# A change to a kernel

A Trainium2 kernel in raw Bass. Each change is traced through the code before it is run; then its result is given, and at the end why.

## The inputs

The reference program's inputs, by name, type and shape:

~~~text
x: float32 [8, 64, 512]
ctx_1024: float32 [8, 256, 256]
L0_xattn_Wq: float32 [512, 2048]
L0_xattn_Wk: float32 [256, 2048]
L0_xattn_Wv: float32 [256, 2048]
L0_xattn_Wo: float32 [2048, 512]
L0_xattn_gq: float32 [128]
L0_xattn_gk: float32 [128]
L0_attn_q_w: float32 [2048, 512]
L0_attn_q_b: float32 [2048]
L0_attn_k_w: float32 [2048, 512]
L0_attn_k_b: float32 [2048]
L0_attn_v_w: float32 [2048, 512]
L0_attn_v_b: float32 [2048]
L0_attn_a_w: float32 [16, 512]
L0_attn_a_b: float32 [16]
L0_attn_b_w: float32 [16, 512]
L0_attn_b_b: float32 [16]
L0_attn_og_w: float32 [2048, 512]
L0_attn_o_w: float32 [512, 2048]
L0_attn_o_b: float32 [512]
L0_ffn_gate_w: float32 [32, 512]
L0_ffn_w1: float32 [32, 512, 352]
L0_ffn_w2: float32 [32, 352, 512]
L0_ffn_w3: float32 [32, 512, 352]
L0_ffn_sw1: float32 [512, 704]
L0_ffn_sw2: float32 [704, 512]
L0_ffn_sw3: float32 [512, 704]
~~~

## The kernel

This version passes the check below. Parts that the changes do not touch are left out, as marked.

~~~python
from contextlib import ExitStack
import concourse.bass as bass
from concourse import mybir
ALU = mybir.AluOpType
ACT = mybir.ActivationFunctionType
AX = mybir.AxisListType
F32 = mybir.dt.float32
F32R = mybir.dt.float32r
I32 = mybir.dt.int32
P = 128
LN_EPS = 1e-5
RMS_EPS = 1e-5
L2_EPS = 1e-12
TOP_K = 6
def perceiver_block(nc, x_in, ctx_in, ctxT_in, Wq, Wk, WkT, Wv, Wo, gq, gk,
                    qwT, q_b, kwT, k_b, vwT, v_b, bwT, b_b, ogwT, owT, o_b,
                    gwT, w1, w2, w3, out):
    T, D = x_in.shape
    NKV, C = ctx_in.shape
    INNER = Wq.shape[1]
    H = INNER // P
    B = 8
    SQ = T // B
    SKV = NKV // B
    TT, DC, CC, KT = T // P, D // P, C // P, NKV // P
    KPB = SKV // P
# ... lines 27 to 31 left out
    with stack:
        def sem(name):
            return stack.enter_context(nc.semaphore(name))
        def sbuf(where, name, shape, dt=F32):
            return where.enter_context(nc.sbuf_tensor(name, shape, dt))
        ps = stack.enter_context(nc.psum_tensor("ps", [P, 8, 512], F32))
# ... lines 38 to 42 left out
        ones = sbuf(stack, "ones", [P, P])
# ... lines 44 to 68 left out
        rkB = sbuf(xat, "rkB", [P, B, SKV])
        sc = sbuf(xat, "sc", [P, B, SKV])
        pT = sbuf(xat, "pT", [P, B, KPB, P])
        u_h = sbuf(xat, "u_h", [P, CC, B, 2, SQ], F32R)
        u_l = sbuf(xat, "u_l", [P, CC, B, 2, SQ], F32R)
        wv_h = sbuf(xat, "wv_h", [P, CC, 2 * P], F32R)
        wv_l = sbuf(xat, "wv_l", [P, CC, 2 * P], F32R)
        sq = sbuf(xat, "sq", [P, B, 2, SQ])
        qn = sbuf(xat, "qn", [P, 2, T])
        kT = sbuf(xat, "kT", [P, 2, NKV])
        rkT = sbuf(xat, "rkT", [2 * KT, P])
        eps_k = sbuf(xat, "eps_k", [P, 1])
        ctx = sbuf(xat, "ctx", [P, KT, C])
# ... lines 82 to 91 left out
        rms = sbuf(xat, "rms", [P, B + 2 * KT])
        rqk = sbuf(xat, "rqk", [P, B + 2 * KT])
        rq = rqk[:, 0:B]
        nmx = sbuf(xat, "nmx", [P, 2, B])
        sm = sbuf(xat, "sm", [P, B])
        rsm = sbuf(xat, "rsm", [P, B])
# ... lines 98 to 120 left out
        at = sbuf(lin, "at", [P, 2, T])
# ... lines 122 to 129 left out
        E = gwT.shape[1]
# ... lines 131 to 170 left out
        before = sbuf(moe, "before", [P, TT + 1, E])
# ... lines 172 to 207 left out
        rk_dram = nc.dram_tensor("rk_scratch", [H * KT, P], F32)
# ... lines 209 to 214 left out
        k_ps, kT_ready, ksq_ready = sem("k_ps"), sem("kT_ready"), sem("ksq_ready")
# ... lines 216 to 228 left out
        q_ps, sq_ready, ss_ps, qn_ready = sem("q_ps"), sem("sq_ready"), sem("ss_ps"), sem("qn_ready")
# ... lines 230 to 343 left out
        def xo_pe_half(e, i, half):
            e.wait_ge(wo_ready, i * 2 + 2)
            e.wait_ge(ao_split, i * 2 + 2)
            for t in (2 * half, 2 * half + 1):
                if t < 2:
                    e.wait_ge(kT_ready, (i + 2) * NK + (2 + t + 1))
# ... lines 350 to 449 left out
        Q4 = P // 4
        kvb = lambda b: slice(b * SKV, (b + 1) * SKV)
        hcol = lambda k: slice(k * P, (k + 1) * P)
        NK = 8
        KB = (6, 7, 0, 1, 4, 5, 6, 7)
        SSB = 4
        RS4 = float(P) ** -0.25
        def ksq(n):
            c, k = n // 2, n % 2
            if k == 1:
                return ksq_1[:, c * G4:(c + 1) * G4].rearrange("p (a n) -> p a n", a=2)
            return ksq_0[c // 2][:, 2 * (c % 2):2 * (c % 2) + 2, :]
# ... lines 462 to 466 left out
        def xa_act_wk(e, p):
            e.wait_ge(wk_in, p * 16 + 16)
            if not isinstance(p, int) or p > 0:
                e.wait_ge(k_ps, p * NK)
            e.activation(wk_h[:, :, :], wk_raw[:, :, :], ACT.Copy).then_inc(wk_hi_s, 1)
        def xa_act_ksq(e, p, n):
            c, k = n // 2, n % 2
            e.wait_ge(kT_ready, p * NK + (n + 1))
            e.activation(ksq(n), kT[:, k, c * G4:(c + 1) * G4].rearrange("p (a n) -> p a n", a=2), ACT.Square,
                         scale=RS4).then_inc(ksq_ready, 1)
        def xa_dve_kT(e, p, n):
            e.wait_ge(k_ps, p * NK + (n + 1))
            e.tensor_copy(kT[:, n % 2, n // 2 * G4:(n // 2 + 1) * G4], ps[:, KB[n], :]).then_inc(kT_ready, 1)
        def xa_dve_rkT(e, p, bank):
            e.wait_ge(rkT_ps, p + 1)
            e.tensor_copy(rkT[:, :], ps[0:2 * KT, bank, 0:P]).then_inc(rkT_ready, 1)
# ... lines 483 to 487 left out
        def xa_act_sq(e, p, k):
            e.wait_ge(q_ps, p * 2 + (k + 1))
            e.activation(sq[:, :, k, :], ps[:, 2 + k, :].rearrange("p (b q) -> p b q", b=B), ACT.Square,
# ... lines 491 to 507 left out
            e.wait_ge(u_ps, i * 4 + (j + 1))
            e.activation(u_h[:, :, 2 * j:2 * j + 2, :, :].rearrange("p c b k q -> p c (b k q)"),
                         ps[:, 4 + j % 2, :].rearrange("p (c n) -> p c n", c=CC), ACT.Copy).then_inc(u_hi_s, 1)
        def xa_pool_wq(e, p):
            e.wait_ge(wq_hi_s, p + 1)
            e.tensor_tensor(wq_l[:, :, :], wq_raw[:, :, :], wq_h[:, :, :], ALU.subtract).then_inc(wq_ready, 1)
        def xa_wk_low(e, p):
            e.wait_ge(wk_hi_s, p + 1)
            e.tensor_tensor(wk_l[:, :, :], wk_raw[:, :, :], wk_h[:, :, :], ALU.subtract).then_inc(wk_ready, 1)
        def xa_pool_wv(e, i):
            e.wait_ge(wv_hi_s, i + 1)
            e.tensor_tensor(wv_l[:, :, :], wv_raw[:, :, :], wv_h[:, :, :], ALU.subtract).then_inc(wv_ready, 1)
        def xa_dve_scores(e, i, j):
            bb = slice(2 * j, 2 * j + 2)
            e.wait_ge(s_ps, i * 4 + (j + 1))
            if isinstance(i, int) and i == 0:
                e.wait_ge(rkB_first, 32)
            else:
                e.wait_ge(rkB_in[j], i * 32)
            e.tensor_tensor(sc[:, bb, :], ps[:, SB[j], :].rearrange("p (b n) -> p b n", b=2), rkB[:, bb, :],
                            ALU.mult).then_inc(s_ready, 1)
            e.wait_ge(s_ready, i * 4 + (j + 1))
            e.tensor_reduce(nmx[:, 0, bb], sc[:, bb, :], AX.X, ALU.max, negate=True).then_inc(soft_step, 1)
            e.wait_ge(soft_step, i * SOFT + MAX_AT[j])
            e.tensor_tensor(nmx[:, 1, bb], nmx[:, 0, bb], rq[:, bb], ALU.mult).then_inc(nmx_ready, 1)
        def xa_dve_norm(e, i, j):
            bb = slice(2 * j, 2 * j + 2)
            e.wait_ge(p_ready, i * 4 + (j + 1))
            e.reciprocal(rsm[:, bb], sm[:, bb]).then_inc(soft_step, 1)
            e.wait_ge(soft_step, i * SOFT + SUM_AT[j])
            e.tensor_tensor(sc[:, bb, :], sc[:, bb, :], rsm[:, bb].unsqueeze(2).to_broadcast([P, 2, SKV]),
                            ALU.mult).then_inc(pn_ready, 1)
        def xa_act_first_rms(e):
            e.wait_ge(first_ss, 1)
            e.activation(rms[:, B:], ps[:, SSB, B:B + 2 * KT], ACT.Sqrt, bias=eps_k[:, 0:1]).then_inc(first_ss, 1)
        def xa_dve_first_rk(e):
            e.wait_ge(first_ss, 2)
            e.reciprocal(rqk[:, B:], rms[:, B:]).then_inc(first_ss, 1)
        def xa_act_first_rms_q(e):
            e.wait_ge(ss_ps, 1)
            e.activation(rms[:, 0:B], ps[:, SSB, 0:B], ACT.Sqrt, bias=eps_k[:, 0:1]).then_inc(rms_ready, 1)
        def xa_dve_first_rq(e):
            e.wait_ge(rms_ready, 1)
            e.reciprocal(rq, rms[:, 0:B]).then_inc(soft_step, 1)
        def xa_act_rms(e, p):
            e.wait_ge(ss_ps, p + 1)
            e.activation(rms[:, :], ps[:, SSB, 0:B + 2 * KT], ACT.Sqrt, bias=eps_k[:, 0:1]).then_inc(rms_ready, 1)
        def xa_dve_rq(e, p):
            e.wait_ge(rms_ready, p + 1)
            e.reciprocal(rqk[:, :], rms[:, :]).then_inc(soft_step, 1)
        def xa_dve_u(e, i, j):
            e.wait_ge(u_hi_s, i * 4 + (j + 1))
            r = lambda a: a[:, :, 2 * j:2 * j + 2, :, :].rearrange("p c b k q -> p c (b k q)")
            e.tensor_tensor(r(u_l), ps[:, 4 + j % 2, :].rearrange("p (c n) -> p c n", c=CC), r(u_h),
                            ALU.subtract).then_inc(u_ready, 1)
        def xa_pe_q(e, p, k):
            e.wait_ge(wq_ready, p + 1)
            for c in range(DC):
                m = mm3(ps[:, 2 + k, :], wq_h[:, c, hcol(k)], wq_l[:, c, hcol(k)], xT_hi[:, c, :], xT_lo[:, c, :],
                        c == 0, c == DC - 1)
            m.then_inc(q_ps, 1)
        def xa_pe_key(e, p, n):
            c, k = n // 2, n % 2
            tk = slice(c * G4, (c + 1) * G4)
            for a in range(CC):
                m = mm3(ps[:, KB[n], :], wk_h[:, a, hcol(k)], wk_l[:, a, hcol(k)], cT_h[:, a, tk], cT_l[:, a, tk],
                        a == 0, a == CC - 1)
            m.then_inc(k_ps, 1)
        def xa_pe_keys(e, i):
            p = i + 1
            e.wait_ge(wk_ready, p + 1)
            for n in range(NK):
                if n < 2 and isinstance(i, int) and i == 0:
                    e.wait_ge(rkT_ready, 1)
                elif n < 2:
                    e.wait_ge(ao_split, i * 2)
                elif n < 6:
                    e.wait_ge(s_ready, i * 4 + (n - 1))
                else:
                    e.wait_ge(kT_ready, p * NK + (n - 5))
# ... lines 588 to 611 stand in the diff
                e.wait_ge(first_ss, 3)
            else:
                e.wait_ge(soft_step, p * SOFT + 1)
            e.transpose(ps[0:2 * KT, bank, 0:P], rqk[:, B:B + 2 * KT], ident[:, :]).then_inc(rkT_ps, 1)
        def xa_pe_scores(e, i, j):
            if j == 0:
                e.wait_ge(qn_ready, i * 2 + 2)
            for n, b in enumerate((2 * j, 2 * j + 1)):
                for k in range(2):
                    m = e.matmul(ps[k * SQ:(k + 1) * SQ, SB[j], n * SKV:(n + 1) * SKV], qn[:, k, b * SQ:(b + 1) * SQ],
                                 kT[:, k, kvb(b)], start=True, stop=True)
            m.then_inc(s_ps, 1)
        def xa_pe_pT(e, i, j):
            e.wait_ge(pn_ready, i * 4 + (j + 1))
            if j >= 2:
                e.wait_ge(pT_ready, i * 4 + (j - 1))
            for n, b in enumerate((2 * j, 2 * j + 1)):
                for t in range(KPB):
                    at = (n * KPB + t) * P
                    m = e.transpose(ps[:, 6 + j % 2, at:at + P], sc[:, b, t * P:(t + 1) * P], ident[:, :])
            m.then_inc(pT_ps, 1)
        def xa_pe_u(e, i, j):
            e.wait_ge(pT_ready, i * 4 + (j + 1))
            if j < 2:
                e.wait_ge(s_ready, i * 4 + (j + 3))
            else:
                e.wait_ge(u_ready, i * 4 + (j - 1))
            for c in range(CC):
                for n, b in enumerate((2 * j, 2 * j + 1)):
                    at = (c * 2 + n) * P
                    for t in range(KPB):
                        m = e.matmul(ps[:, 4 + j % 2, at:at + P], ctx[:, b * KPB + t, hcol(c)], pT[:, b, t, :],
                                     start=t == 0, stop=t == KPB - 1)
            m.then_inc(u_ps, 1)
        def xa_pe_ao(e, i):
            e.wait_ge(wv_ready, i + 1)
            e.wait_ge(u_ready, i * 4 + 4)
            for k in range(2):
                for c in range(CC):
                    m = mm3(ps[:, 6 + k, :], wv_h[:, c, hcol(k)], wv_l[:, c, hcol(k)],
                            u_h[:, c, :, k, :], u_l[:, c, :, k, :], c == 0, c == CC - 1)
                m.then_inc(ao_ps, 1)
        def xa_pe_ao_half(n, k):
            bb = slice(n * B // 2, (n + 1) * B // 2)
            for c in range(CC):
                m = mm3(ps[:, 6 + k, ao_half(n)], wv_h[:, c, hcol(k)], wv_l[:, c, hcol(k)],
                        u_h[:, c, bb, k, :], u_l[:, c, bb, k, :], c == 0, c == CC - 1)
            return m
        K_, Q_, V_, G_ = range(4)
        OB = (2, 4)
        def la_act_split(e, n, p):
            e.wait_ge(lw_in[n], p * 16 + 16)
            e.activation(lw_h[n][:, :, :], lw_raw[n][:, :, :], ACT.Copy).then_inc(lw_hi_s[n], 1)
        def la_pool_split(e, n, p):
            e.wait_ge(lw_hi_s[n], p + 1)
            e.tensor_tensor(lw_l[n][:, :, :], lw_raw[n][:, :, :], lw_h[n][:, :, :], ALU.subtract).then_inc(lw_ready[n], 1)
        def la_proj(e, n, k, bank):
            for c in range(DC):
                m = mm3(ps[:, bank, :], lw_h[n][:, c, hcol(k)], lw_l[n][:, c, hcol(k)], xT_hi[:, c, :], xT_lo[:, c, :],
                        c == 0, c == DC - 1)
            return m
        def la_pe_v(e, i, t):
            tk = slice(t * P, (t + 1) * P)
            for c in range(DC):
                m = mm3(ps[:, 4 + t // 2, (t % 2) * 2 * P:(t % 2 + 1) * 2 * P], xT_hi[:, c, tk], xT_lo[:, c, tk],
                        lw_h[V_][:, c, :], lw_l[V_][:, c, :], c == 0, c == DC - 1)
            if t % 2:
                m.then_inc(v_ps, 1)
        def la_pe_q_sum(e, i, k):
            e.wait_ge(q_sq_split, i * 2 + (k + 1))
            e.matmul(ps[:, 2 + k, :], ones_r[:, :], q_sqh[:, k, :], start=True, stop=False)
            e.matmul(ps[:, 2 + k, :], ones_r[:, :], q_sql[:, k, :], start=False, stop=True).then_inc(q_ss_ps, 1)
        def la_pe_k_sum(e):
            for n in range(2):
                for s in range(TT):
                    for c in range(2):
                        m = e.matmul(ps[c * SQ:(c + 1) * SQ, 6, n * TT + s:n * TT + s + 1],
                                     kq_sq[:, n, s * P + c * SQ:s * P + (c + 1) * SQ], ones[:, 0:1], start=True, stop=True)
            m.then_inc(k_ss_ps, 1)
        def la_pe_at(e, i):
# ... lines 692 to 698 left out
        def la_pe_o(e, i):
            e.wait_ge(v_ready, i * 2 + 2)
            for k in range(2):
# ... lines 702 to 706 left out
                for t in range(TT):
                    for c in range(2):
                        for d in range(2):
                            m = e.matmul(ps[d * SQ:(d + 1) * SQ, OB[k] + c, t * SQ:(t + 1) * SQ],
                                         vt[c * SQ:(c + 1) * SQ, t, k * P + d * SQ:k * P + (d + 1) * SQ],
                                         at[c * SQ:(c + 1) * SQ, k, t * P + c * SQ:t * P + (c + 1) * SQ],
# ... lines 713 to 796 left out
        def la_dve(e, i):
# ... lines 798 to 818 left out
            for k in range(2):
                e.wait_ge(at_ps, i * 2 + (k + 1))
                e.tensor_tensor(at[:, k, :].rearrange("p (t n) -> p t n", t=TT),
# ... lines 822 to 1091 left out
        def _(e):
# ... lines 1093 to 1117 left out
            rk_w = rk_dram.ap().rearrange("(h r) n -> h r n", r=2 * KT)
            rk_b = rk_dram.ap().rearrange("(h k t) n -> h k (t n)", k=2, t=KT)
            rk_r = rk_dram.ap().rearrange("(h k j t) n -> h k j (t n)", k=2, j=JB, t=KT // JB)
# ... lines 1121 to 1164 left out
            e.wait_ge(ss_ps, HP)
# ... lines 1166 to 1229 left out
        def _(e):
            e.memset(ident[:, :], 0.0).then_inc(consts, 1)
            e.memset(ones[:, :], 1.0).then_inc(consts, 1)
# ... lines 1233 to 1300 left out
        def _(e):
# ... lines 1302 to 1328 left out
            def pair(i, more=True, y=None):
# ... lines 1330 to 1338 left out
                for n in range(NK):
# ... lines 1340 to 1446 left out
        def _(e):
# ... lines 1448 to 1477 left out
            def pair(i, y=None):
# ... lines 1479 to 1490 left out
                for n in range(1, NK):
# ... lines 1492 to 1558 left out
            step(e.tensor_copy(ones_r[:, :], ones[:, :]))
# ... lines 1560 to 1628 left out
            def counts():
# ... lines 1630 to 1637 left out
                e.tensor_scalar(valid_B[:, :], ones[:, :], cnt[:, 1:2], None, ALU.mult).then_inc(small_dve, 1)
# ... lines 1639 to 1678 left out
            def items():
                for t in range(TT):
                    q = slice(t * TOP_K, (t + 1) * TOP_K)
                    e.tensor_tensor(item[:, q, 0, :], iota_e[:, 0:ML].unsqueeze(1).to_broadcast([P, TOP_K, ML]),
                                    slot_rm[:, 1, q].unsqueeze(2).to_broadcast([P, TOP_K, ML]), ALU.is_equal).then_inc(dve_step, 1)
                steps[0] += TT
                e.wait_ge(dve_step, steps[0])
                for t in range(TT):
                    q = slice(t * TOP_K, (t + 1) * TOP_K)
                    e.tensor_tensor(item[:, q, 1, :], item[:, q, 0, :],
                                    top_w[:, t, 0:TOP_K].unsqueeze(2).to_broadcast([P, TOP_K, ML]), ALU.mult).then_inc(dve_step, 1)
                steps[0] += TT
                e.wait_ge(dve_step, steps[0])
                for t in range(TT):
                    q = slice(t * TOP_K, (t + 1) * TOP_K)
                    e.tensor_scalar(item[:, q, 0, :], item[:, q, 0, :], tok_1[:, t:t + 1], None, ALU.mult).then_inc(dve_step, 1)
                steps[0] += TT
                e.wait_ge(dve_step, steps[0])
                e.sem_inc(small_dve, 1)
            def tokens():
                e.wait_ge(small_ps, PS_TOKENS)
                rows = ps[:, 4, LC:LC + 2 * ML]
                step(e.tensor_scalar(tl_f[:, 0, :], rows[:, 0:ML], 0.0, spare[:, 0:1], ALU.is_equal, ALU.mult))
                step(e.scalar_tensor_tensor(tl_f[:, 1, :], rows[:, 0:ML], 1.0, tl_f[:, 0, :], ALU.subtract, ALU.add))
                step(e.tensor_copy(wl[:, :], rows[:, ML:2 * ML]))
                e.tensor_copy(tl[:, :], tl_f[:, 1, :]).then_inc(small_dve, 1)
            router_steps = (router, choices, counts, places, lambda: (lists(), seats()), items, tokens)
            for u in range(NSH):
                if u >= 2:
                    ex_dve_x(e, u - 2)
                ex_dve_h(e, u % 2, u)
                if u == NSH - 2:
                    for n in range(2):
                        ex_dve_w13(e, 0, n, 5 + n, 0)
                if u < len(router_steps):
                    router_steps[u]()
                if u == NSH - 2:
                    e.wait_ge(small_dve, DV_TOKENS)
                    ex_dve_take(e, 0, 0)
                    ex_dve_take(e, 1, 1)
            last_i = last_turn(e)
            ex_dve_w13(e, 1, 0, 7, raw_slot(e, 1))
            ex_dve_xT(e, 0, 0)
            ex_dve_take(e, 2, 0)
            ex_dve_w13(e, 1, 1, 8, raw_slot(e, 1))
            raw = 0
            for m in range(4):
                raw = ex_dve(e, m // 2, m % 2, raw)
            with e.Fori(2, last_i) as i:
                raw = ex_dve(e, i, 0, raw_slot(e, i * 2))
                ex_dve(e, i, 1, raw)
            ahead_i = turn_ahead(e)
            raw = ex_dve(e, last_i, 0, raw_slot(e, last_i * 2), ahead_i)
            ex_dve(e, last_i, 1, raw, ahead_i, last=True)
            ex_dve_hT_low(e, last_i * 2 + 1, 1)
            ex_dve_ob_low(e, last_i, 0)
            ex_dve_ob_low(e, last_i, 1)
            e.wait_ge(y0_in, 16)
            e.wait_ge(scratch_io, IO_X)
            for t in range(TT):
                e.wait_ge(part_arrived[t], 32)
                e.tensor_tensor(x[:, t, :], y_back[0][:, t, :], y_back[1][:, t, :], ALU.add).then_inc(y_sum, 1)
            for t in range(TT):
                e.wait_ge(last_ps, t + 1)
                e.wait_ge(y_sum, t + 1)
                e.tensor_tensor(x[:, t, :], x[:, t, :], ps[:, t, :], ALU.add).then_inc(out_ready, 1)
        @block.tensor
        def _(e):
            e.wait_ge(consts, 2)
            for _ in range(21):
                e.matmul(ps[:, 0, 0:P], ones[:, :], ones[:, :], start=True, stop=True)
            e.wait_ge(consts, 6)
            e.wait_ge(wk_ready, 1)
            for n in range(NK):
                if n % 2 == 0:
                    e.wait_ge(cT_ready, n // 2 + 1)
                if n >= 6:
                    e.wait_ge(kT_ready, n - 5)
                xa_pe_key(e, 0, n)
            for t in range(TT):
                if t < 2:
                    e.wait_ge(kT_ready, t + 5)
                ln_tile_pe(e, 0, t, xn_a)
            xa_pe_k_ss(e, 0).then_inc(first_ss, 1)
            e.wait_ge(xT_ready, TT)
            xa_pe_q(e, 0, 0)
            xa_pe_rkT(e, 0, 6)
            xa_pe_q(e, 0, 1)
            e.wait_ge(sq_ready, 2)
            xa_pe_q_ss(e).then_inc(ss_ps, 1)
            def pair(i, y=None):
                for j in range(JB):
                    if j == 2 and y is None:
                        e.wait_ge(rms_ready, 1)
                    if j >= 2 and y is not None:
                        e.wait_ge(u_ready, y * 4 + (j + 1))
                    xa_pe_scores(e, i, j)
                if y is not None:
                    xa_pe_ao(e, y)
                xa_pe_q(e, i + 1, 0)
                xa_pe_q(e, i + 1, 1)
                xa_pe_keys(e, i)
                if y is not None:
                    xo_pe_half(e, y, 0)
                xa_pe_ss(e, i + 1)
                if y is not None:
                    xo_pe_half(e, y, 1)
                else:
                    e.wait_ge(ctx_in_s, 16)
                xa_pe_rkT(e, i + 1, 5)
                xa_pe_pT(e, i, 0)
                xa_pe_pT(e, i, 1)
                xa_pe_u(e, i, 0)
                xa_pe_pT(e, i, 2)
                e.wait_ge(rkT_ready, i + 2)
                xa_pe_u(e, i, 1)
                xa_pe_pT(e, i, 3)
                xa_pe_u(e, i, 2)
                xa_pe_u(e, i, 3)
            pair(0)
            with e.Fori(1, HP - 1) as i:
                pair(i, i - 1)
            def last_pair(i):
                for j in range(JB):
                    if j >= 2:
                        e.wait_ge(u_ready, (i - 1) * 4 + (j + 1))
                    xa_pe_scores(e, i, j)
                    if j == 2:
                        e.wait_ge(u_ready, (i - 1) * 4 + 4)
                        xa_pe_ao(e, i - 1)
                xo_pe(e, i - 1, last=True)
                xa_pe_pT(e, i, 0)
                xa_pe_pT(e, i, 1)
                xa_pe_u(e, i, 0)
                xa_pe_pT(e, i, 2)
                xa_pe_u(e, i, 1)
                xa_pe_pT(e, i, 3)
                xa_pe_u(e, i, 2)
                e.wait_ge(wv_ready, i + 1)
                e.wait_ge(u_ready, i * 4 + 2)
                e.wait_ge(pT_ready, i * 4 + 4)
                for k in range(2):
                    xa_pe_ao_half(0, k).then_inc(ao_ps, 1)
                xa_pe_u(e, i, 3)
                e.wait_ge(wo_ready, i * 2 + 2)
                e.wait_ge(x_ready, i * TT)
                e.wait_ge(ao_split, i * 2 + 2)
                xo_pe_tile(i, 0, YL[0])
                e.wait_ge(u_ready, i * 4 + 4)
                for k in range(2):
                    xa_pe_ao_half(1, k).then_inc(ao_ps, 1)
                xo_pe_tile(i, 1, YL[1])
                e.wait_ge(ao_split, AO)
                xo_pe_tile(i, 2, YL[2])
                ln_tile_pe(e, 1, 0, xn_b)
                xo_pe_tile(i, 3, YL[3])
            last_pair(HP - 1)
            e.wait_ge(y_ps, X1)
            e.sem_inc(wo_mm, H)
            la_pe_first(e)
            with e.Fori(1, HP) as i:
                la_pe(e, i)
            wo_pe_first(e)
            wo_pe(e)
            def gate_logits():
                e.wait_ge(small_lo, SP_ROUTER)
# ... lines 1845 to 1853 left out
            def running():
                e.wait_ge(rt_dve, 2)
                e.wait_ge(pool_consts, 9)
                at = slice(P, P + TT * E)
                e.matmul(ps[:, 4, at], strict[:, :], chosen[:, :, :].rearrange("p t n -> p (t n)"), start=True, stop=False)
                e.matmul(ps[:, 4, at], ones[:, :], before[:, 0:TT, :].rearrange("p t n -> p (t n)"), start=False, stop=True)
                m = e.matmul(ps[:, 4, 2 * P:2 * P + 1], chosen4[:, :, :].rearrange("p n j -> p (n j)"), ones[:, 0:1],
                             start=True, stop=True)
                m.then_inc(small_ps, 1)
            def prefix():
# ... lines 1864 to 1866 left out
                e.matmul(ps[:, 4, c + 1:c + 2], ones[:, :], cnt[:, 1:2], start=True, stop=True)
                e.matmul(ps[:, 4, c + 2:c + 2 + E], valid_B[:, :], below[:, :], start=True, stop=True).then_inc(small_ps, 1)
            def order():
                e.wait_ge(small_dve, DV_ORDER)
                for n, at in enumerate((LC, LC + ML, 2 * P)):
                    m = e.matmul(ps[0:1, 4, at:at + ML], part[:, n:n + 1], m_hot[:, :], start=True, stop=True)
# ... lines 1873 to 1965 left out
~~~

## The check

Each version is built for the chip and then run in the instruction-level simulator with its race detector on. The run must end, and the outputs must be finite and agree with the reference within bounds. A version can fail by a data race, a semaphore race, a deadlock, NaN or inf, wrong values, a read of memory that it has not written, or a refusal by the build. The simulator fills memory that was never written with NaN and refuses most reads of bytes that still belong to an earlier tile. The race detector takes semaphore waits and drains, with what follows from them, as order. Queue order serves between TensorE's matmuls and transposes, except in the row-tile case below; on another engine it does not order a compute instruction's write after an earlier compute instruction's read, whatever the distance. It also counts as data races, when nothing orders them, two engines on one PSUM bank and 32-partition quadrant, reads included; two matmuls from different row tiles of one tiling mode into one bank and quadrant; and two Pool instructions in which different Q7 cores both read or both write the same 16 partitions, the cores being counted from each operand's start partition. A wait on an engine's compute instruction covers its earlier compute instructions. Most reads of SBUF or PSUM bytes last written under another tensor's name are refused, padding included.

## Change 1, to the kernel above

~~~diff
--- before.py
+++ after.py
@@ -588,24 +588,24 @@
                 xa_pe_key(e, p, n)
         def xa_pe_ss(e, p):
             e.wait_ge(sq_ready, p * 2 + 2)
-            xa_pe_k_ss(e, p)
-            xa_pe_q_ss(e).then_inc(ss_ps, 1)
+            xa_pe_q_ss(e)
+            xa_pe_k_ss(e, p).then_inc(ss_ps, 1)
         def xa_pe_k_ss(e, p):
             e.wait_ge(kT_ready, p * NK + NK)
             e.wait_ge(ksq_ready, p * NK + NK)
-            for n in range(NK):
-                for s in range(4):
-                    col = B + n % 2 * KT + n // 2 * 4 + s
+            for k in range(2):
+                for t in range(KT):
+                    col = B + k * KT + t
                     for r in range(4):
-                        at = s % 2 * P + r * Q4
-                        m = e.matmul(ps[r * Q4:(r + 1) * Q4, SSB, col:col + 1], ksq(n)[:, s // 2, at:at + Q4],
-                                     ones[:, 0:1], start=True, stop=True)
+                        at = t % 2 * P + r * Q4
+                        m = e.matmul(ps[r * Q4:(r + 1) * Q4, SSB, col:col + Q4], ksq(t // 4 * 2 + k)[:, t % 4 // 2, at:at + Q4],
+                                     ones[:, 0:Q4], start=True, stop=True)
             return m
         def xa_pe_q_ss(e):
             for b in range(B):
                 for r in range(4):
-                    m = e.matmul(ps[r * Q4:(r + 1) * Q4, SSB, b:b + 1],
-                                 sq[:, b, r // 2, r % 2 * Q4:(r % 2 + 1) * Q4], ones[:, 0:1], start=True, stop=True)
+                    m = e.matmul(ps[r * Q4:(r + 1) * Q4, SSB, b:b + Q4],
+                                 sq[:, b, r // 2, r % 2 * Q4:(r % 2 + 1) * Q4], ones[:, 0:Q4], start=True, stop=True)
             return m
         def xa_pe_rkT(e, p, bank):
             if isinstance(p, int) and p == 0:
~~~

### Trace

1. The diff, hunk by hunk.
 - `xa_pe_ss`: `xa_pe_q_ss(e)` now comes before `xa_pe_k_ss(e, p)`, and the `ss_ps` increment moves to the last k matmul. Bank `SSB` = 4.
 - `xa_pe_k_ss`: loops over `k, t` instead of `n, s`; output `col:col + Q4`, moving operand `ones[:, 0:Q4]`. Bank 4, buffers `ksq`, `ones`.
 - `xa_pe_q_ss`: output `b:b + Q4`, moving operand `ones[:, 0:Q4]`. Bank 4, buffers `sq`, `ones`.

2. Shapes. `ps[:, SB[j], :]` is split as two b of `SKV`, so SKV = 256, KPB = 2, NKV = 2048, KT = 16. `Q4` = 32. The k columns are 8..39. The last k matmul writes 39..70, inside the bank's 512 fp32 columns. Is the operand legal? Stationary is [128, 32], moving is [128, 32], and the output is 32 partitions starting at 0/32/64/96 by 32 columns; `ones` is [P, P], set by its memset before the `consts` waits. This is legal.

3. Does the new index map agree with the old one? With n = 2c + k and t = 4c + s, the old column is 8 + 16k + 4c + s and the new one is 8 + 16k + t. `ksq(t // 4 * 2 + k)` is `ksq(2c + k)`, `t % 4 // 2` is `s // 2`, and `t % 2` is `s % 2`. For t = 0, 7, 15 with k = 1: ksq(1) half 0 part 0, ksq(3) half 1 part 1, ksq(7) half 1 part 1. The map is unchanged.

4. Do the wide tails damage good columns? Within a quadrant r the starts ascend: 8, 9, ..., 39. Column c is last written by the matmul that starts at c. All use `start=True`, and the Trainium skill's TensorE page says matmuls complete in program order. For q, starts 0..7 leave 0..7 right and garbage in 8..38. In `xa_pe_ss` the k matmuls come afterwards, replace 8..39 and never touch 0..7. The values survive the tails.

5. The first pass runs k first, then q: `xa_pe_k_ss(e, 0).then_inc(first_ss, 1)` and later `xa_pe_q_ss(e).then_inc(ss_ps, 1)`. The q tails now overwrite k columns 8..38. Has ACT read them? `xa_act_first_rms` reads `B:B + 2 * KT` and raises `first_ss` to 2, DVE raises it to 3, and `xa_pe_rkT(e, 0, 6)` on the PE waits `first_ss` >= 3 before q_ss. After that `xa_act_first_rms_q` reads only `0:B`. The clobber is harmless.

6. Accumulation bits: `start=True` clears bits of bank 4 over each quadrant written. Every matmul here has start and stop both true, so no open group in bank 4 loses bits. All stationary operands span 128 partitions, so there is one row tile and queue order serves between the PE writes.

7. The swap in `xa_pe_ss` moves waits as well. Before, the sequence was `sq_ready` p*2+2, then `kT_ready` p*8+8, then `ksq_ready` p*8+8, and only then the first write to bank 4. Now q_ss writes bank 4 after `sq_ready` alone; the two k waits come after those 32 matmuls. What else lives in bank 4? `KB = (6, 7, 0, 1, 4, 5, 6, 7)`: key n = 4 of the same pair p is written to `ps[:, 4, :]` by `xa_pe_key`, and DVE reads it in `e.tensor_copy(kT[...], ps[:, KB[n], :]).then_inc(kT_ready, 1)`, giving kT_ready p*8+5. Is q_ss ordered behind that copy?

8. Pair 0, p = 1. The PE issues keys n = 0..7. Waits on the way: n = 4 has `s_ready` 3, n = 5 has `s_ready` 4, n = 6 has `kT_ready` 9, n = 7 has `kT_ready` 10. The copy of n = 4 gives kT_ready 13. With y None no `xo_pe_half` stands between. Then `xa_pe_ss(e, 1)` waits `sq_ready` 4 and writes `ps[0:32, 4, 0:32]`. The `kT_ready` waits on the PE itself reach 10, three short of 13.

9. A middle pair, i = 2, y = 1, p = 3. `xo_pe_half(e, 1, 0)` adds `kT_ready` (1+2)*8 + 3 and + 4, that is 27 and 28. The bank 4 copy gives 3*8 + 5 = 29. It is one short. The `ao_split` wait there concerns the previous pair's output, and its producer is left out. The last pair issues no `xa_pe_ss`, so p = HP-1 is the final occurrence, with the same counts.

10. Could `sq_ready` p*2+2 carry the order? `xa_act_sq` waits `q_ps` p*2+(k+1), and the PE raises that before `xa_pe_keys` begins. The printed body has no wait on `kT_ready`. It would cover the copy only if ACT's program put `ksq(n)` with n >= 4 ahead of `sq`; the ACT order at lines 1330 to 1338 is left out, but the `for n in range(NK)` loop follows those lines, and q is ready before the keys. No printed line gives the order.

11. Consequence: the PE may write columns 0..38 of bank 4 while DVE still reads key 4 there. The Trainium skill's PSUM page says a TensorE write and a VectorE read of one bank and quadrant at once raise a collision, and the check counts the pair as a race even before values change. If the write lands first, kT of chunk 2 also takes wrong values in its first 39 columns, but the detector speaks first.

12. Readers afterwards: `xa_act_rms` waits `ss_ps` p+1, now on the last k matmul, which covers q by PE order. `xa_pe_u` into bank 4 follows `xa_pe_rkT`'s `soft_step` wait, after the rms read. Both close.

13. Weighing: the tails, indices and first pass hold. The fault is the write of q_ss into bank 4 ahead of the `kT_ready` p*8+8 wait, unordered with DVE's copy of key 4 on every printed line. The remaining doubt is the unseen ACT order. The forecast is a data race on PSUM bank 4.

Verdict before the run: it fails with a data race (chance of passing: 22 in 100).

### Result

The version failed with a data race.

~~~text
PsumBankConflict: PSUM bank conflict (core 0): DVE READ(ps) and the earlier PE WRITE(ps) both use PSUM bank 4, partitions 0-31, and nothing orders them: the earlier instruction is PE instruction #359 and engine DVE is only synchronized with PE instructions through #340.
Prior Instruction I-4496 :  PE Matmult wait:S[sq_ready]>=4 out=[dt.float32@ps_set+2048:[[4096, 32], [1, 32]]] in=[dt.float32@ones_set:[[128, 128], [1, 32]], dt.float32@sq_set:[[1024, 128], [1, 32]]] start_tensor_calc=True stop_tensor_calc=True tile_size=(128, 32) tile_position=(0, 0) 
Current Instruction I-2719 : DVE TensorCopy wait:S[k_ps]>=13 out=[dt.float32@kT_set+1024:[[4096, 128], [1, 512]]] in=[dt.float32@ps_set+2048:[[4096, 128], [1, 512]]]  update:S[kT_ready]++1
~~~

## Trying a fix

Steps 7 and 8 found this: `sq_ready` >= 4 is p = 1's first q sum, and `k_ps` >= 13 is DVE's copy of key 4. The repair can put a `kT_ready` wait before `xa_pe_q_ss(e)`; there it covers every p and keeps the swap.

~~~diff
--- before.py
+++ after.py
@@ -589,4 +589,5 @@
         def xa_pe_ss(e, p):
             e.wait_ge(sq_ready, p * 2 + 2)
+            e.wait_ge(kT_ready, p * NK + NK)
             xa_pe_q_ss(e)
             xa_pe_k_ss(e, p).then_inc(ss_ps, 1)
~~~

The wait for p*8 + 8 includes the key 4 copy, the increment to p*8 + 5, so bank 4 is free before the first q sum. All eight keys are issued by then, and `xa_pe_k_ss` already waits for the same count with only matmuls between, so no deadlock is added. The wide tails stay inside the bank and good columns are rewritten last. A left-out reader of the tail columns is the small remaining risk. Chance of passing: 93 in 100.

The patched version passed the check.

The run confirms that a `kT_ready` wait ahead of the q sums suffices in the simulator; the patched version was not run on a chip. It cures the fault and keeps the swap, indices and wide columns. Key 4 needs a count of p*8 + 5, so waiting for p*8 + 8 gives up overlap of the q sums with DVE's copies of keys 5 to 7. The first pass already has this order.

## Why change 1 failed

The check decides the case: two engines on one PSUM bank and 32-partition quadrant must be ordered. Before the change `xa_pe_k_ss(e, p)` ran first, so the waits at its head also protected the q sums behind it. A chip would be exposed whenever the write and the read overlap, and a write that lands first replaces key sums not yet copied (not run).

The trace in hindsight. Steps 7 and 8 decided it and hold.

Step 10 left a doubt that rested on left-out lines, the ACT order of `sq` and `ksq`. The result settles it: the simulator took the q matmul before DVE's copy, so `sq_ready` did not hold it behind that copy. The copy was not ordered after the write either, since DVE was synchronized with the PE only through #340 and the write is #359.

The margin of one in step 9 (28 against 29) was not reached by the failing run. The patched version kept the wide columns and the new indices and passed, which agrees with steps 3 to 5 in the simulator.

To carry over. When two calls that write one PSUM bank are swapped, check which waits stood inside the call that used to be first, and whether the new first write still follows every earlier access, read or write, by another engine to that bank in the quadrants it writes.
